# Gated causal cross-attention followed by a top-8 mixture-of-experts feed-forward

A Trainium2 kernel in raw Bass, and a series of changes to it. Each change is traced through the code, then its result is given.

The kernel takes 32 tiles of 128 tokens through layer norm and 16-head causal cross-attention in a software pipeline. In it the tensor engine transposes and multiplies, the scalar engine copies and exponentiates, the vector engine normalises and reduces, and GpSimd masks the scores. Between masks GpSimd scales the expert weights by powers of two and splits them into two fp16 parts. A second phase normalises again, computes the gate and the routing weights, and a third runs 32 steps of gate, up and down products, six chunks each, whose results are added into `ysum`. The last block transposes `ysum` back, adds it to `xs` and stores the rows. Within a block, ordering between engines, and much of it within one engine, is by explicit counting semaphores.

## The inputs

The reference program's inputs, by name, type and shape:

~~~text
x: float32 [64, 64, 256]
ctx_2048: float32 [64, 64, 256]
g_xattn: float32 [1]
g_ffn: float32 [1]
L0_ffn_gate_w: float32 [256, 32]
L0_ffn_w_gate: float32 [32, 256, 96]
L0_ffn_w_up: float32 [32, 256, 96]
L0_ffn_w_down: float32 [32, 96, 256]
~~~

## The kernel

This version passes the check below. Parts that the changes do not touch are left out, as marked.

~~~python
from contextlib import ExitStack
import concourse.bass as bass
from concourse import mybir
P = 128
F32 = mybir.dt.float32
F16 = mybir.dt.float16
BF16 = mybir.dt.bfloat16
I32 = mybir.dt.int32
ALU = mybir.AluOpType
ACT = mybir.ActivationFunctionType
AX = mybir.AxisListType
RMAX = bass.bass_isa.ReduceOp.max
HEADS = 16
TOP_K = 8
EPS = 1e-5
MASKED = -10000.0
EXP_FLOOR = -104.0
def build(nc, x, ctx_in, g_xattn, g_ffn, gate_w, w_gate, w_up, w_down, out):
    B, S, D = x.shape
    E, _, INTER = w_gate.shape
    T = B * S
    NT = T // P
    HD = D // HEADS
    KT = D // P
    CAP = 2 * (T * TOP_K // E)
    G4 = P // 32
    NM = E // G4
    NI = INTER // 32
    NB = 512
    TPB = NB // P
    SLOT = NI * P * KT
# ... lines 32 to 36 left out
    def sbuf(stack, name, shape, dt):
        return stack.enter_context(nc.sbuf_tensor(name, shape, dt))
    def psum(stack, name, shape, dt):
        return stack.enter_context(nc.psum_tensor(name, shape, dt))
    def sem(name):
        return persist.enter_context(nc.semaphore(name))
    with persist:
# ... lines 44 to 61 left out
        wmax_all = sbuf(persist, "wmax_all", [P, 3], F32)
        pow2 = sbuf(persist, "pow2", [P, 3], F32)
        inv2 = sbuf(persist, "inv2", [P, 3], F32)
        inv24 = sbuf(persist, "inv24", [P, 3 * NM], F32)
        wfac = sbuf(persist, "wfac", [P, 1], F32)
        yfac = sbuf(persist, "yfac", [P, 1], F32)
        x_in = [sem(f"x_in{i}") for i in range(4)]
        small_in = sem("small_in")
        w_in = [sem(f"w_in{i}") for i in range(3)]
        zeros_set, masks_set = sem("zeros_set"), sem("masks_set")
        tanh_done = sem("tanh_done")
        stat_step = sem("stat_step")
        sqrt_done = sem("sqrt_done")
        wmax_done, wmax_shared, scale_step = sem("wmax_done"), sem("wmax_shared"), sem("scale_step")
        split_done = sem("split_done")
        def finish_stats(dve, base):
            me, m2e, mo, m2o = (stats[:, :, k] for k in (1, 2, 4, 5))
            count = [base]
            def step(instruction):
                count[0] += 1
                instruction.then_inc(stat_step, 1)
                dve.wait_ge(stat_step, count[0])
# ... lines 84 to 90 left out
            return count[0]
        def finish_rstd(dve, base, which):
            count = [base]
            def step(instruction):
                count[0] += 1
                instruction.then_inc(stat_step, 1)
                dve.wait_ge(stat_step, count[0])
# ... lines 98 to 104 left out
        STATS = 7
        RSTD = 5
        with nc.Block() as block:
            @block.sync
            def _(sp):
                for i in range(4):
                    n = NT // 4
                    sp.dma_start(xs[:, i * n:(i + 1) * n, :],
                                 x_rows[i * n * P:(i + 1) * n * P, :].rearrange("(t p) d -> p t d", p=P)
                                 ).then_inc(x_in[i], 16)
                sp.dma_start(gatew[:, :, :], gate_w.rearrange("(k p) e -> p k e", p=P)).then_inc(small_in, 16)
                for i, g in enumerate((g_xattn, g_ffn)):
                    sp.dma_start(gates[:, i:i + 1], g.rearrange("(a b) -> a b", b=1).to_broadcast([P, 1])
                                 ).then_inc(small_in, 16)
                for n, w in ((0, w_gate), (1, w_up)):
                    at = (1 + n * NM) * SLOT
                    sp.dma_start(wall32[:, at:at + NM * SLOT].rearrange("p (a i) -> p a i", i=INTER),
                                 w.rearrange("e (k p) i -> p (e k) i", p=P)).then_inc(w_in[n], 16)
                at = (1 + 2 * NM) * SLOT
                for q in range(G4):
                    for i in range(NI):
                        sp.dma_start(wall32[32 * q:32 * q + 32, at:at + NM * SLOT].rearrange(
                            "p (m i n) -> p i m n", m=NM, i=NI)[:, i],
                            w_down.rearrange("(m q) (i r) n -> q i r m n", q=G4, r=32)[q, i]).then_inc(w_in[2], 16)
            @block.gpsimd
            def _(pool):
                nc.gpsimd.memset(identf[:, :], 0.0).then_inc(zeros_set, 1)
                nc.gpsimd.memset(identb[:, :], 0.0).then_inc(zeros_set, 1)
                nc.gpsimd.memset(tri[:, :], 1.0).then_inc(zeros_set, 1)
                nc.gpsimd.memset(sel[:, :, :], 0.0).then_inc(zeros_set, 1)
                nc.gpsimd.memset(parity[:, :], 1.0).then_inc(zeros_set, 1)
                nc.gpsimd.memset(onesb[:, :], 1.0).then_inc(zeros_set, 1)
                pool.wait_ge(zeros_set, 6)
                made = [0]
                def mask(v, compare, fill, base, pattern, per_row):
                    nc.gpsimd.affine_select(out=v, in_=v, compare_op=compare, fill=fill, base=base, pattern=pattern,
                                            channel_multiplier=per_row).then_inc(masks_set, 1)
                    made[0] += 1
                    pool.wait_ge(masks_set, made[0])
                for m in (identf, identb):
                    mask(m[:, :], ALU.not_equal, 1.0, 0, [[-1, P]], 1)
                mask(tri[:, :], ALU.is_gt, 0.0, 0, [[1, P]], -1)
                for part in range(3):
                    mask(sel[part * E:(part + 1) * E, :, :].rearrange("p m (q r) -> p m q r", q=G4),
                         ALU.not_equal, 1.0, 0, [[-G4, NM], [-1, G4], [0, 32]], 1)
                for g in range(G4):
                    even, odd = (parity[32 * g:32 * g + 32, h:h + 1] for h in range(2))
                    mask(even, ALU.is_ge, 0.0, HD - 1, [[0, 1]], -1)
                    mask(odd, ALU.is_ge, 0.0, -HD, [[0, 1]], 1)
            @block.vector
            def _(dve):
                for i in range(4):
                    dve.wait_ge(x_in[i], 16)
                    with nc.vector.Fori(i * NT // 4, (i + 1) * NT // 4) as t:
                        nc.vector.bn_stats(stats[:, bass.ds(t, 1), :], xs[:, bass.ds(t, 1), :]).then_inc(stat_step, 1)
                dve.wait_ge(stat_step, NT)
                finish_stats(dve, NT)
                finish_rstd(dve, NT + STATS, 1)
            @block.scalar
            def _(act):
                act.wait_ge(stat_step, NT + STATS)
                nc.scalar.activation(va[:, :], vb[:, :], ACT.Sqrt).then_inc(sqrt_done, 1)
                act.wait_ge(small_in, 48)
                nc.scalar.activation(tanhg[:, :], gates[:, :], ACT.Tanh).then_inc(tanh_done, 1)
                act.wait_ge(tanh_done, 1)
        with ExitStack() as phase:
            cnat = [sbuf(phase, f"cnat{i}", [P, D], F32) for i in range(2)]
# ... lines 172 to 195 left out
            FIRST, LAST = -3, NT + 3
            LOOP = (4, NT - 4)
# ... lines 198 to 205 left out
            def has(j):
                return not isinstance(j, int) or 0 <= j < NT
            def wait(engine, s, count):
                if not isinstance(count, int) or count > 0:
                    engine.wait_ge(s, count)
            def landed(j, b, per):
                return (j - b) * 8 * per + 16 * per
            with nc.Block() as block:
                @block.sync
                def _(sp):
                    def step(n, k):
                        j, b = n + 3, (k + 3) % 2
                        if has(j):
                            wait(sp, tqk_done, j - 1)
                            sp.dma_start(cnat[b][:, :], ctx_rows[bass.ds(j * P, P), :]).then_inc(cnat_in[b], 16)
                        j, b = n, k % 2
                        if has(j):
                            wait(sp, v_done, j - 1)
                            src = ctx_rows[bass.ds(j * P, P), :].rearrange("(b s) d -> s b d", b=2)
                            for half in range(2):
                                sp.dma_start(cdup[b][64 * half:64 * half + 64, :, :], src).then_inc(cdup_in[b], 16)
                    pipeline(nc.sync, step)
                @block.tensor
                def _(pe):
                    def step(n, k):
                        j, b = n + 1, (k + 1) % 2
                        if has(j):
                            wait(pe, ln_done, j + 1)
                            wait(pe, cnat_in[b], landed(j, b, 1))
                            wait(pe, q_done, j)
                            wait(pe, k_done, j)
                            for c in range(KT):
                                nc.tensor.transpose(qk_ps[:, c, :], xn[b][:, c * P:(c + 1) * P], identf[:, :])
                            for c in range(KT):
                                last = nc.tensor.transpose(qk_ps[:, KT + c, :], cnat[b][:, c * P:(c + 1) * P],
                                                           identf[:, :])
                            last.then_inc(tqk_done, 1)
                        j, b = n - 2, k % 2
                        if has(j):
                            wait(pe, exp_done, j + 1)
                            wait(pe, pT_done, j)
                            for c in range(HEADS // 2):
                                last = nc.tensor.transpose(pT_ps[:, c, :], pr[b][:, c * P:(c + 1) * P], identf[:, :])
                            last.then_inc(tp_done, 1)
                        j, b = n, k % 2
                        if has(j):
                            wait(pe, q_done, j + 1)
                            wait(pe, k_done, j + 1)
                            wait(pe, s_copied, j)
                            for c in range(KT):
                                for h in range(2):
                                    for g in range(G4):
                                        rows = slice(32 * g, 32 * g + 32)
                                        last = nc.tensor.matmul(
                                            s_ps[64 * h:64 * h + 64, g, c * P:(c + 1) * P],
                                            qT[b][rows, c, 64 * h:64 * h + 64],
                                            kpair[b][rows, 2 * c + h, :, :].rearrange("p a s -> p (a s)"),
                                            start=True, stop=True)
                            last.then_inc(s_done, 1)
                        j, b = n - 3, (k + 1) % 2
                        if has(j):
                            wait(pe, pT_done, j + 1)
                            wait(pe, v_done, j + 1)
                            wait(pe, att_done, j)
                            for c in range(HEADS // 2):
                                g, half = c // 2, c % 2
                                pair = half * G4 + g
                                for h in range(2):
                                    last = nc.tensor.matmul(
                                        o_ps[64 * h:64 * h + 64, pair * 34:pair * 34 + 34],
                                        pT[b][:, c, 64 * h:64 * h + 64],
                                        vpair[b][:, h, pair, :, :].rearrange("p a d -> p (a d)"),
                                        start=True, stop=True)
                            last.then_inc(pv_done, 1)
                    pipeline(nc.tensor, step)
                @block.scalar
                def _(act):
                    def step(n, k):
                        j, b = n - 2, k % 2
                        if has(j):
                            wait(act, sub_done, j + 1)
                            wait(act, tp_done, j - 1)
                            nc.scalar.activation(pr[b][:, :], sc[b][:, :, :].rearrange("p h s -> p (h s)"),
                                                 ACT.Exp).then_inc(exp_done, 1)
                        j, b = n + 1, (k + 1) % 2
                        if has(j):
                            wait(act, k_done, j + 1)
                            wait(act, s_done, j - 1)
                            nc.scalar.activation(qT[b][:, :, :], qk_ps[:, 0:KT, :], ACT.Copy).then_inc(q_done, 1)
                        j, b = n - 2, k % 2
                        if has(j):
                            wait(act, tp_done, j + 1)
                            wait(act, pv_done, j - 1)
                            nc.scalar.activation(pT[b][:, :, :], pT_ps[:, :, :], ACT.Copy).then_inc(pT_done, 1)
                        j, b = n, k % 2
                        if has(j):
                            wait(act, s_done, j + 1)
                            wait(act, exp_done, j - 1)
                            nc.scalar.activation(sc[b][:, :, :].rearrange("p (g a) s -> p g (a s)", g=G4),
                                                 s_ps[:, :, 0:2 * P], ACT.Copy, scale=HD ** -0.5).then_inc(s_copied, 1)
                    pipeline(nc.scalar, step)
                    act.wait_ge(stat_step, NT + STATS + RSTD + NT + STATS)
                    nc.scalar.activation(va[:, :], vb[:, :], ACT.Sqrt).then_inc(sqrt_done, 1)
                @block.vector
                def _(dve):
# ... lines 311 to 318 left out
                    def step(n, k):
                        j, b = n + 1, (k + 1) % 2
                        if has(j):
                            wait(dve, tqk_done, j + 1)
                            wait(dve, s_done, j - 1)
                            nc.vector.tensor_tensor(
                                kpair[b][:, :, :, :],
                                qk_ps[:, KT:2 * KT, :].rearrange("p c (h s) -> p (c h) s", h=2)[:, :, None, :]
                                .to_broadcast([P, 2 * KT, 2, S]),
                                parity[:, None, :, None].to_broadcast([P, 2 * KT, 2, S]),
                                ALU.mult).then_inc(k_done, 1)
                        j, b = n + 2, k % 2
                        if has(j):
                            wait(dve, tqk_done, j - 1)
                            nc.vector.tensor_scalar(xn[b][:, :], xs[:, bass.ds(j, 1), :], mean[:, bass.ds(j, 1)],
                                                    rstd[:, bass.ds(j, 1)], ALU.subtract, ALU.mult
                                                    ).then_inc(ln_done, 1)
                        j, b = n - 2, k % 2
                        if has(j):
                            wait(dve, cdup_in[b], landed(j, b, 2))
                            wait(dve, pv_done, j - 1)
                            src = cdup[b][:, :, :].rearrange("p h (c a d) -> p h c a d", a=2, d=HD)
                            for half in range(2):
                                rows = slice(64 * half, 64 * half + 64)
                                last = nc.vector.tensor_copy(vpair[b][rows, :, :, half, 0:HD], src[rows, :, :, half, :])
                            last.then_inc(v_done, 1)
                        j, b = n - 1, (k + 1) % 2
                        if has(j):
                            wait(dve, masked, 2 * j + 2)
                            wait(dve, sub_done, j)
                            nc.vector.tensor_reduce(smax[:, :], sc[b][:, :, :], AX.X, ALU.max).then_inc(max_done, 1)
                            wait(dve, max_done, j + 1)
                            nc.vector.tensor_tensor(sc[b][:, :, :], sc[b][:, :, :],
                                                    smax[:, :, None].to_broadcast([P, HEADS, S]),
                                                    ALU.subtract).then_inc(sub_done, 1)
                        j = n - 3
                        if has(j):
                            wait(dve, pv_done, j + 1)
                            wait(dve, x1_done, j)
                            nc.vector.reciprocal(rden[:, :], o_v[:, :, HD]).then_inc(rden_step, 1)
                            wait(dve, rden_step, 2 * j + 1)
                            nc.vector.tensor_scalar(rden[:, :], rden[:, :], tanhg[:, 0:1], None, ALU.mult
                                                    ).then_inc(rden_step, 1)
                            wait(dve, rden_step, 2 * j + 2)
                            nc.vector.tensor_tensor(att[:, :, :], o_v[:, :, 0:HD],
                                                    rden[:, :, None].to_broadcast([P, HEADS, HD]),
                                                    ALU.mult).then_inc(att_done, 1)
                            wait(dve, att_done, j + 1)
                            row = xs[:, bass.ds(j, 1), :]
                            nc.vector.tensor_tensor(row, row, att[:, :, :].rearrange("p h d -> p (h d)")[:, None, :],
                                                    ALU.add).then_inc(x1_done, 1)
                            wait(dve, x1_done, j + 1)
                            nc.vector.bn_stats(stats[:, bass.ds(j, 1), :], row).then_inc(stat_step, 1)
                    SPLIT = 8
# ... lines 373 to 377 left out
                    for i in range(3):
                        at = (1 + i * NM) * SLOT
                        dve.wait_ge(w_in[i], 16 if i < 2 else 16 * G4 * NI)
                        nc.vector.tensor_reduce(wmax[:, i:i + 1], wall32[:, at:at + NM * SLOT], AX.X, ALU.max,
                                                apply_absolute_value=True).then_inc(wmax_done, 1)
                    with nc.vector.Fori(SPLIT, SPLIT + 1, 2) as n:
                        step(n, 0)
                        step(n + 1, 1)
                    dve.wait_ge(wmax_shared, 1)
                    nc.vector.tensor_scalar(pow2[:, :].bitcast(I32), wmax_all[:, :].bitcast(I32), 0x7F800000, None,
                                            ALU.bitwise_and).then_inc(scale_step, 1)
# ... lines 389 to 393 left out
                    nc.vector.tensor_copy(inv24[:, :].rearrange("p (t m) -> p t m", m=NM),
                                          inv2[:, :, None].to_broadcast([P, 3, NM])).then_inc(scale_step, 1)
                    nc.vector.tensor_scalar(wfac[:, :], inv2[:, 0:1], 0.125, None, ALU.mult).then_inc(scale_step, 1)
                    nc.vector.tensor_scalar(yfac[:, :], pow2[:, 0:1], pow2[:, 1:2], pow2[:, 2:3],
# ... lines 398 to 407 left out
                    base = NT + STATS + RSTD + NT
                    dve.wait_ge(stat_step, base)
                    finish_stats(dve, base)
                    finish_rstd(dve, base + STATS, 2)
                @block.gpsimd
                def _(pool):
                    fill = nc.gpsimd.to_reg(MASKED)
                    def mask(j, b):
                        pool.wait_ge(s_copied, j + 1)
                        for half in range(2):
                            v = sc[b][64 * half:64 * half + 64, :, :]
                            nc.gpsimd.affine_select(out=v, in_=v, compare_op=ALU.is_ge, fill=fill, base=0,
                                                    pattern=[[0, HEADS], [-1, S]], channel_multiplier=1
                                                    ).then_inc(masked, 1)
                    def split(k, expand):
                        n = SLOT
                        src = wall32[:, bass.ds((k + 1) * n, n)]
                        nc.gpsimd.tensor_tensor(src, src, inv24[:, bass.ds(k, 1)].to_broadcast([P, n]), ALU.mult
                                                ).then_inc(split_done, 1)
                        pool.wait_ge(split_done, 3 * k + 1)
                        for part in range(2):
                            for half in range(KT if expand else 1):
                                if expand:
                                    s = src.rearrange("p (q c i r) -> p c i q r", q=G4, c=KT, i=NI)[:, half]
                                    hi, lo = (wall[:, bass.ds((2 * k + a) * n + half * NI * P, NI * P)].rearrange(
                                        "p (i q r) -> p i q r", i=NI, q=G4) for a in range(2))
                                else:
                                    s = src
                                    hi, lo = (wall[:, bass.ds((2 * k + a) * n, n)] for a in range(2))
                                if part == 0:
                                    last = nc.gpsimd.tensor_copy(hi, s)
                                else:
                                    last = nc.gpsimd.tensor_tensor(lo, s, hi, ALU.subtract)
                            last.then_inc(split_done, 1)
                            pool.wait_ge(split_done, 3 * k + 2 + part)
                    AFTER = NT - 3 * NM
                    with nc.gpsimd.Fori(0, AFTER - 1, 2) as j:
                        mask(j, 0)
                        mask(j + 1, 1)
                    pool.wait_ge(wmax_done, 3)
                    pool.wait_ge(masked, 2 * AFTER)
                    nc.gpsimd.partition_all_reduce(wmax_all[:, :], wmax[:, :], P, RMAX).then_inc(wmax_shared, 1)
                    pool.wait_ge(wmax_shared, 1)
                    mask(AFTER, 0)
                    mask(AFTER + 1, 1)
                    mask(AFTER + 2, 0)
                    mask(AFTER + 3, 1)
                    pool.wait_ge(scale_step, 4)
                    pool.wait_ge(masked, 2 * (AFTER + 4))
                    with nc.gpsimd.Fori(0, 2 * NM - 1, 2) as k:
                        split(k, True)
                        mask(k + AFTER + 4, 0)
                        pool.wait_ge(masked, 2 * (k + AFTER + 5))
                        split(k + 1, True)
                        mask(k + AFTER + 5, 1)
                        pool.wait_ge(masked, 2 * (k + AFTER + 6))
                    with nc.gpsimd.Fori(2 * NM, 3 * NM - 5, 2) as k:
                        split(k, False)
                        mask(k + AFTER + 4, 0)
                        pool.wait_ge(masked, 2 * (k + AFTER + 5))
                        split(k + 1, False)
                        mask(k + AFTER + 5, 1)
                        pool.wait_ge(masked, 2 * (k + AFTER + 6))
                    with nc.gpsimd.Fori(3 * NM - 4, 3 * NM) as k:
                        split(k, False)
        late = ExitStack()
        with late:
            xh = sbuf(late, "xh", [P, KT, T], F16)
            xl = sbuf(late, "xl", [P, KT, T], F16)
            wT = sbuf(late, "wT", [3 * E, T], BF16)
            with ExitStack() as phase:
                xn2 = [sbuf(phase, f"xn2_{i}", [P, D], F32) for i in range(2)]
# ... lines 480 to 503 left out
                with nc.Block() as block:
# ... lines 505 to 526 left out
                        def step(instruction):
                            count[0] += 1
                            instruction.then_inc(r_step, 1)
                            dve.wait_ge(r_step, count[0])
                        def over_e(v):
                            return v[:, :, None].to_broadcast([P, NT, E])
# ... lines 533 to 564 left out
                    def _(pe):
                        def transpose(t, b):
                            wait(pe, n2_done, t + 1)
                            wait(pe, f_done, t - 1)
                            wait(pe, lo_done, t - 1)
                            for c in range(KT):
                                last = nc.tensor.transpose(x_ps[b][:, c * P:(c + 1) * P],
                                                           xn2[b][:, c * P:(c + 1) * P], identf[:, :])
                            last.then_inc(t2_done, 1)
                        def gate(t, b):
                            wait(pe, f_done, t + 1)
                            for c in range(KT):
                                last = nc.tensor.matmul(lg_ps[:, bass.ds(t, 1), :], xTf[b][:, c, :], gatew[:, c, :],
                                                        start=(c == 0), stop=(c == KT - 1))
                            last.then_inc(lg_done, 1)
                        transpose(0, 0)
                        with nc.tensor.Fori(0, NT - 3, 2) as t:
                            transpose(t + 1, 1)
                            gate(t, 0)
                            transpose(t + 2, 0)
                            gate(t + 1, 1)
                        transpose(NT - 1, 1)
                        gate(NT - 2, 0)
                        gate(NT - 1, 1)
                        pe.wait_ge(r_step, 6)
                        pe.wait_ge(cum_done, NT)
                        half = NT // 2
                        for i in range(2):
                            at = slice(i * half, (i + 1) * half)
                            nc.tensor.matmul(pos_ps[:, at, :], tri[:, :], mk[:, at, :], start=True, stop=False)
                            last = nc.tensor.matmul(pos_ps[:, at, :], onesb[:, :], cum[:, at, :],
                                                    start=False, stop=True)
                        last.then_inc(pos_done, 1)
                        pe.wait_ge(w3_done, 1)
                        for i in range(4):
                            if i >= 2:
                                pe.wait_ge(wt_copied, i - 1)
                            for t in range(8):
                                last = nc.tensor.transpose(
                                    wT_ps[0:3 * E, i % 2, t * P:(t + 1) * P],
                                    w3[:, i * 8 + t, :, :].rearrange("p a e -> p (a e)"), identb[:, :])
                            last.then_inc(wt_done, 1)
                    @block.scalar
                    def _(act):
                        def copies(t, b):
                            wait(act, t2_done, t + 1)
                            wait(act, lg_done, t - 1)
                            src = x_ps[b][:, 0:KT * P].rearrange("p (c n) -> p c n", c=KT)
                            nc.scalar.activation(xTf[b][:, :, :], src, ACT.Copy).then_inc(f_done, 1)
                            nc.scalar.activation(xh[:, :, bass.ds(t * P, P)], src, ACT.Copy).then_inc(hi_done, 1)
                        by_two(nc.scalar, copies)
                        act.wait_ge(r_step, 3)
                        nc.scalar.activation(ex[:, :, :], lg[:, :, :], ACT.Exp).then_inc(e_done, 1)
                    @block.gpsimd
                    def _(pool):
                        nc.gpsimd.memset(cum[:, 0, :], 0.0).then_inc(cum_done, 1)
                        pool.wait_ge(r_step, 6)
                        for t in range(1, NT):
                            pool.wait_ge(cum_done, t)
                            nc.gpsimd.tensor_tensor(cum[:, t, :], cum[:, t - 1, :], mk[:, t - 1, :], ALU.add
                                                    ).then_inc(cum_done, 1)
            with ExitStack() as phase:
                NS = (T // NB) * (NM // 2)
                SPB = NM // 2
                CH = 2 * NI
# ... lines 630 to 634 left out
                hh = [sbuf(phase, f"hh{i}", [P, NB], F16) for i in range(NI)]
                hl = [sbuf(phase, f"hl{i}", [P, NB], F16) for i in range(NI)]
                g_ps = [psum(phase, f"g_ps{i}", [P, NB], F32) for i in range(2)]
                u_ps = [psum(phase, f"u_ps{i}", [P, NB], F32) for i in range(2)]
                b_ps = psum(phase, "b_ps", [P, NB], F32)
                f_ps = psum(phase, "f_ps", [P, NB], F32)
                y_ps = psum(phase, "y_ps", [P, KT, NB], F32)
                gu_done, silu_done, wb_made, wb_copied, sgw_done = (sem(n) for n in (
                    "gu_done", "silu_done", "wb_made", "wb_copied", "sgw_done"))
                h_done, hh_done, hl_done, down_done, y_added, y_zero = (sem(n) for n in (
                    "h_done", "hh_done", "hl_done", "down_done", "y_added", "y_zero"))
                yt_done, ft_done, fin_done, stored = sem("yt_done"), sem("ft_done"), sem("fin_done"), sem("stored")
                def over_steps(engine, step, start, end):
                    with engine.Fori(start, end) as s:
                        step(s)
                def block_of(s):
                    return s // SPB if isinstance(s, int) else nc.s_assert_within(
                        s >> 2, 0, T // NB - 1, skip_runtime_bounds_check_because="the loop ends at NS")
                def pair_of(s):
                    return s % SPB if isinstance(s, int) else nc.s_assert_within(
                        s & 3, 0, SPB - 1, skip_runtime_bounds_check_because="the loop ends at NS")
                with nc.Block() as block:
                    @block.tensor
                    def _(pe):
# ... lines 659 to 664 left out
                        def gate_up(s, j):
                            c = CH * s + j
                            wait(pe, silu_done, c - 1)
                            wait(pe, h_done, c - 1)
                            tok = block_of(s) * NB
                            for n, dst in ((0, g_ps), (1, u_ps)):
                                base = (pair_of(s) * 2 + (n * NM + j // NI)) * (2 * SLOT) + (j % NI) * P
                                terms = [(part, xp, half) for half in range(KT) for part, xp in
                                         ((0, xh), (0, xl), (1, xh))]
                                for i, (part, xp, half) in enumerate(terms):
                                    last = nc.tensor.matmul(
                                        dst[j % 2][:, :], wall[:, bass.ds(base + part * SLOT + half * NI * P, P)],
                                        xp[:, half, bass.ds(tok, NB)], start=(i == 0), stop=(i == len(terms) - 1))
                            last.then_inc(gu_done, 1)
                        def down(s, j):
                            c = CH * s + j
                            wait(pe, hl_done, c + 1)
                            if j == 0:
                                wait(pe, y_added, s)
                            base = (pair_of(s) * 2 + (2 * NM + j // NI)) * (2 * SLOT) + (j % NI) * D
                            for half in range(KT):
                                for i, (part, hp) in enumerate(((0, hh), (0, hl), (1, hh))):
                                    last = nc.tensor.matmul(
                                        y_ps[:, half, :], wall[:, bass.ds(base + part * SLOT + half * P, P)],
                                        hp[j % NI][:, :], start=(j == 0 and i == 0), stop=(j == CH - 1 and i == 2))
                            last.then_inc(down_done, 1)
                        def step(s):
                            gate_up(s, 2)
                            down(s, 0)
                            spread(s, 1)
                            gate_up(s, 3)
                            down(s, 1)
                            gate_up(s, 4)
                            down(s, 2)
                            gate_up(s, 5)
                            down(s, 3)
# ... lines 701 to 713 left out
                    @block.scalar
                    def _(act):
                        def copy_wb(s, a):
                            wait(act, wb_made, 2 * s + a + 1)
                            wait(act, sgw_done, CH * (s - 1) + NI * (a + 1))
                            nc.scalar.activation(wb[a][:, :], b_ps[:, :], ACT.Copy).then_inc(wb_copied, 1)
                        def silu(s, j):
                            c = CH * s + j
                            wait(act, gu_done, c + 1)
                            wait(act, h_done, c - 1)
                            nc.scalar.activation(sg[j % 2][:, :], g_ps[j % 2][:, :], ACT.Silu, scale=pow2[:, 0:1]
                                                 ).then_inc(silu_done, 1)
                        def hi(s, j):
                            c = CH * s + j
                            wait(act, h_done, c + 1)
                            wait(act, down_done, c - 2)
                            nc.scalar.activation(hh[j % NI][:, :], hf[j % 2][:, :], ACT.Copy).then_inc(hh_done, 1)
                        def step(s, first=False):
                            for j in range(CH):
                                if j % NI == 0:
                                    copy_wb(s, j // NI)
                                silu(s, j)
                                if j:
                                    hi(s, j - 1)
                            hi(s, CH - 1)
                        step(0)
                        over_steps(nc.scalar, step, 1, NS)
                    @block.gpsimd
                    def _(pool):
                        nc.gpsimd.memset(ysum[:, :, :], 0.0).then_inc(y_zero, 1)
                        def step(s):
                            for j in range(CH):
                                c = CH * s + j
                                pool.wait_ge(silu_done, c + 1)
                                if j % NI == 0:
                                    pool.wait_ge(wb_copied, 2 * s + j // NI + 1)
                                nc.gpsimd.tensor_tensor(sg[j % 2][:, :], sg[j % 2][:, :], wb[j // NI][:, :], ALU.mult
                                                        ).then_inc(sgw_done, 1)
                        over_steps(nc.gpsimd, step, 0, NS)
                    @block.vector
                    def _(dve):
                        dve.wait_ge(y_zero, 1)
                        def hidden(s, j):
                            c = CH * s + j
                            wait(dve, sgw_done, c + 1)
                            wait(dve, hl_done, c - 1)
                            nc.vector.tensor_tensor(hf[j % 2][:, :], sg[j % 2][:, :], u_ps[j % 2][:, :], ALU.mult
                                                    ).then_inc(h_done, 1)
                        def lo(s, j):
                            c = CH * s + j
                            wait(dve, hh_done, c + 1)
                            wait(dve, down_done, c - 2)
                            nc.vector.tensor_tensor(hl[j % NI][:, :], hf[j % 2][:, :], hh[j % NI][:, :], ALU.subtract
                                                    ).then_inc(hl_done, 1)
                        def add(s):
                            wait(dve, down_done, CH * (s + 1))
                            wait(dve, y_added, s)
                            v = ysum[:, :, bass.ds(block_of(s) * NB, NB)]
                            nc.vector.tensor_tensor(v, v, y_ps[:, :, :], ALU.add).then_inc(y_added, 1)
                        def step(s, before):
                            hidden(s, 0)
                            lo(s, 0)
                            hidden(s, 1)
                            lo(s, 1)
                            if before:
                                add(s - 1)
                            for j in range(2, CH):
                                hidden(s, j)
                                lo(s, j)
                        step(0, False)
                        with nc.vector.Fori(1, NS) as s:
                            step(s, True)
                        add(NS - 1)
                        dve.wait_ge(y_added, NS)
                with nc.Block() as block:
                    @block.scalar
                    def _(act):
                        def step(t, b):
                            wait(act, ft_done, t - 1)
                            nc.scalar.activation(yt[b][:, :, :], ysum[:, :, bass.ds(t * P, P)], ACT.Copy
                                                 ).then_inc(yt_done, 1)
                        by_two(nc.scalar, step)
                    @block.tensor
                    def _(pe):
                        def step(t, b):
                            wait(pe, yt_done, t + 1)
                            wait(pe, fin_done, t - 1)
                            for c in range(KT):
                                last = nc.tensor.transpose(g_ps[b][:, c * P:(c + 1) * P],
                                                           yt[b][:, c, :], identf[:, :])
                            last.then_inc(ft_done, 1)
                        by_two(nc.tensor, step)
                    @block.vector
                    def _(dve):
                        def step(t, b):
                            wait(dve, ft_done, t + 1)
                            row = xs[:, bass.ds(t, 1), :]
                            nc.vector.scalar_tensor_tensor(row, g_ps[b][:, 0:D][:, None, :], yfac[:, 0:1], row,
                                                           ALU.mult, ALU.add).then_inc(fin_done, 1)
                        by_two(nc.vector, step)
                    @block.sync
                    def _(sp):
                        n = 4
                        with nc.sync.Fori(0, NT // n) as i:
                            sp.wait_ge(fin_done, i * n + n)
                            sp.dma_start(out_rows[bass.ds(i * (n * P), n * P), :].rearrange("(t p) d -> p t d", p=P),
                                         xs[:, bass.ds(i * n, n), :]).then_inc(stored, 16)
                        sp.wait_ge(stored, 16 * (NT // n))
_INS = ['x', 'ctx_2048', 'g_xattn', 'g_ffn', 'L0_ffn_gate_w', 'L0_ffn_w_gate', 'L0_ffn_w_up', 'L0_ffn_w_down']
def kernel(**inputs):
# ... lines 824 to 829 left out
    for name in _INS:
        a = _np.ascontiguousarray(inputs[name])
        arrays[f"in_{name}_dram"] = a
        args.append(nc.dram_tensor(f"in_{name}_dram", a.shape, _mybir.dt.from_np(a.dtype), kind="ExternalInput").ap())
    args.append(nc.dram_tensor("out_0_dram", arrays["in_x_dram"].shape, _mybir.dt.float32, kind="ExternalOutput").ap())
# ... lines 835 to 838 left out
~~~

## The check

Each version is built for the chip and then run in the instruction-level simulator with its race detector on. The run must end, and the outputs must be finite and agree with the reference within bounds. A version can fail by a data race (a PSUM bank conflict among them), a semaphore race, a deadlock, NaN or inf, wrong values, a read of memory that it has not written, or a refusal by the build. The simulator fills memory that was never written with NaN and refuses most reads of bytes that still belong to an earlier tile.

## Change 1, to the kernel above

~~~diff
--- before.py
+++ after.py
@@ -578,7 +578,11 @@
                                                         start=(c == 0), stop=(c == KT - 1))
                             last.then_inc(lg_done, 1)
                         transpose(0, 0)
-                        with nc.tensor.Fori(0, NT - 3, 2) as t:
+                        transpose(1, 1)
+                        gate(0, 0)
+                        transpose(2, 0)
+                        gate(1, 1)
+                        with nc.tensor.Fori(2, NT - 3, 2) as t:
                             transpose(t + 1, 1)
                             gate(t, 0)
                             transpose(t + 2, 0)
@@ -641,8 +645,8 @@
                 y_ps = psum(phase, "y_ps", [P, KT, NB], F32)
                 gu_done, silu_done, wb_made, wb_copied, sgw_done = (sem(n) for n in (
                     "gu_done", "silu_done", "wb_made", "wb_copied", "sgw_done"))
-                h_done, hh_done, hl_done, down_done, y_added, y_zero = (sem(n) for n in (
-                    "h_done", "hh_done", "hl_done", "down_done", "y_added", "y_zero"))
+                h_done, hh_done, hl_done, down_done, y_added = (sem(n) for n in (
+                    "h_done", "hh_done", "hl_done", "down_done", "y_added"))
                 yt_done, ft_done, fin_done, stored = sem("yt_done"), sem("ft_done"), sem("fin_done"), sem("stored")
                 def over_steps(engine, step, start, end):
                     with engine.Fori(start, end) as s:
@@ -680,7 +684,7 @@
                             c = CH * s + j
                             wait(pe, hl_done, c + 1)
                             if j == 0:
-                                wait(pe, y_added, s)
+                                wait(pe, y_added, s + 1)
                             base = (pair_of(s) * 2 + (2 * NM + j // NI)) * (2 * SLOT) + (j % NI) * D
                             for half in range(KT):
                                 for i, (part, hp) in enumerate(((0, hh), (0, hl), (1, hh))):
@@ -740,7 +744,7 @@
                         over_steps(nc.scalar, step, 1, NS)
                     @block.gpsimd
                     def _(pool):
-                        nc.gpsimd.memset(ysum[:, :, :], 0.0).then_inc(y_zero, 1)
+                        nc.gpsimd.memset(ysum[:, :, :], 0.0).then_inc(y_added, 1)
                         def step(s):
                             for j in range(CH):
                                 c = CH * s + j
@@ -752,7 +756,6 @@
                         over_steps(nc.gpsimd, step, 0, NS)
                     @block.vector
                     def _(dve):
-                        dve.wait_ge(y_zero, 1)
                         def hidden(s, j):
                             c = CH * s + j
                             wait(dve, sgw_done, c + 1)
~~~

The change peels the first round off the tensor engine's `transpose`/`gate` loop, and has the `ysum` memset signal `y_added` instead of `y_zero`, with only `down`'s wait raised by one. Two things are to be checked: whether the last `add` into `ysum` is ordered before the next block's reads given `dve.wait_ge(y_added, NS)`, and whether the memset is ordered before `add(0)`.

`y_added` now counts one increment from the memset and one from each of the 32 `add` calls (`NS` = 32). `dve.wait_ge(y_added, NS)` is therefore met with `add(31)` possibly still running. That call writes tokens 3584–4095 of `ysum`, which the scalar engine reads from its step t = 28 on, behind `wait(act, ft_done, t - 1)`. Twenty-seven increments of `ft_done` include a tensor-engine step with t of at least 26, which passed `wait(pe, fin_done, t - 1)`. So 25 vector instructions queued behind `add(31)` had completed. They stand behind `add(31)` in a strict FIFO queue, so their completion covers `add(31)` too, and the last sum is in place.

`add(0)` waits for `down_done` at 6, and `down(0, 0)` waits for `y_added` at 1. No `add` can have run by then, so that 1 is the memset's, and the memset precedes `add(0)` through the tensor engine. `hidden` and `lo` never touch `ysum`. For later steps the wait on `y_added` at s inside `add(s)` covers one `add` fewer than before, but its `down_done` count includes `down(s, 0)`, which waited for `y_added` at s + 1, so `add(s - 1)` has finished.

The peeled round makes the same `transpose` and `gate` calls in the same order.

Verdict: it passes the check.

Result: the version passed the check.

## Change 2, on top of change 1

~~~diff
--- before.py
+++ after.py
@@ -645,8 +645,8 @@
                 y_ps = psum(phase, "y_ps", [P, KT, NB], F32)
                 gu_done, silu_done, wb_made, wb_copied, sgw_done = (sem(n) for n in (
                     "gu_done", "silu_done", "wb_made", "wb_copied", "sgw_done"))
-                h_done, hh_done, hl_done, down_done, y_added = (sem(n) for n in (
-                    "h_done", "hh_done", "hl_done", "down_done", "y_added"))
+                h_done, hh_done, hl_done, down_done, y_added, y_zero = (sem(n) for n in (
+                    "h_done", "hh_done", "hl_done", "down_done", "y_added", "y_zero"))
                 yt_done, ft_done, fin_done, stored = sem("yt_done"), sem("ft_done"), sem("fin_done"), sem("stored")
                 def over_steps(engine, step, start, end):
                     with engine.Fori(start, end) as s:
@@ -770,7 +770,7 @@
                                                     ).then_inc(hl_done, 1)
                         def add(s):
                             wait(dve, down_done, CH * (s + 1))
-                            wait(dve, y_added, s)
+                            wait(dve, y_added, s + 1)
                             v = ysum[:, :, bass.ds(block_of(s) * NB, NB)]
                             nc.vector.tensor_tensor(v, v, y_ps[:, :, :], ALU.add).then_inc(y_added, 1)
                         def step(s, before):
@@ -787,7 +787,7 @@
                         with nc.vector.Fori(1, NS) as s:
                             step(s, True)
                         add(NS - 1)
-                        dve.wait_ge(y_added, NS)
+                        dve.wait_ge(y_added, NS + 1)
                 with nc.Block() as block:
                     @block.scalar
                     def _(act):
~~~

The change raises the vector engine's two waits on `y_added` by one, in `add` and after `add(NS - 1)`, and declares a semaphore `y_zero` that nothing uses. Two things are to be checked: whether `y_added` always reaches `s + 1` before `add(s)` and `NS + 1` at the end, and whether the waits of `add` and `down` on `y_added` and `down_done` form no cycle.

`y_added` receives one increment from the memset and one from each `add`, 33 in all with `NS` = 32. Before the raised wait, `add(s)` waits for `down_done` at `CH * (s + 1)`, six per step. No `down` of step s + 1 can supply any of these, because `down(s + 1, 0)` waits for `y_added` at s + 2, which needs `add(s)` itself. The count therefore includes `down(s, 0)`, which passed `wait(pe, y_added, s + 1)`. The raised wait in `add` is already met whenever it is reached. At the end the 33rd increment is that of `add(NS - 1)`, so the final wait ends when the last sum is written.

Followed backwards, `down(s, 0)` needs `add(s - 1)`, and that needs the six `down` calls of step s - 1 and the earlier `add` calls. Each such round lowers s by one. The chain stops at `down(0, 0)`, which of these semaphores needs only the memset's increment. The memset is GpSimd's first instruction in the block, with no wait before it, so no cycle forms. `y_zero` is neither incremented nor waited on and can block nothing.

Verdict: it passes the check.

Result: the version passed the check.

## Change 3, to the kernel above

~~~diff
--- before.py
+++ after.py
@@ -345,7 +345,6 @@
                         j, b = n - 1, (k + 1) % 2
                         if has(j):
                             wait(dve, masked, 2 * j + 2)
-                            wait(dve, sub_done, j)
                             nc.vector.tensor_reduce(smax[:, :], sc[b][:, :, :], AX.X, ALU.max).then_inc(max_done, 1)
                             wait(dve, max_done, j + 1)
                             nc.vector.tensor_tensor(sc[b][:, :, :], sc[b][:, :, :],
@@ -354,7 +353,6 @@
                         j = n - 3
                         if has(j):
                             wait(dve, pv_done, j + 1)
-                            wait(dve, x1_done, j)
                             nc.vector.reciprocal(rden[:, :], o_v[:, :, HD]).then_inc(rden_step, 1)
                             wait(dve, rden_step, 2 * j + 1)
                             nc.vector.tensor_scalar(rden[:, :], rden[:, :], tanhg[:, 0:1], None, ALU.mult
@@ -447,7 +445,6 @@
                     pool.wait_ge(wmax_done, 3)
                     pool.wait_ge(masked, 2 * AFTER)
                     nc.gpsimd.partition_all_reduce(wmax_all[:, :], wmax[:, :], P, RMAX).then_inc(wmax_shared, 1)
-                    pool.wait_ge(wmax_shared, 1)
                     mask(AFTER, 0)
                     mask(AFTER + 1, 1)
                     mask(AFTER + 2, 0)
~~~

The change removes three waits: on `sub_done` before the `tensor_reduce` into `smax`, on `x1_done` before the `reciprocal` into `rden`, and on `wmax_shared` after `partition_all_reduce`. Two things are to be checked: whether the previous tile's subtraction has finished reading `smax` before `tensor_reduce` overwrites it, and whether every reader of `wmax_all` is still ordered behind `partition_all_reduce`.

`smax` is one buffer for all tiles. Step 1 of the vector engine reduces tile 0 into it, waits for `max_done` and issues the subtraction that reads it; step 2 reduces tile 1 into it. The `j = n - 3` block of step 1 is skipped. Before its reduction, step 2 issues the `kpair` multiply, `xn` and two `vpair` copies. Their `tqk_done` at 4 needs `ln_done` at 4 and `k_done` at 3, both from vector instructions before the subtraction. `masked` at 4 needs `s_copied` at 2, whose `exp_done` count is 0. No wait covers tile 0's subtraction, so the write of `smax` races with its read. On a chip four instructions of a strict FIFO queue stand between, so harm is unlikely; the check requires the wait.

`dve.wait_ge(wmax_shared, 1)` still precedes the read of `wmax_all`, so its readers are ordered. A second fault is that `mask(AFTER, 0)` follows the 128-row reduction unwaited, and its half starting at row 64 gives rows to other Q7 cores. It stands behind `masked` at 16, so the `smax` race is met first.

Verdict: it fails with a data race.

Result: the version failed with a data race.

~~~text
RaceCondition: Single-core race (core 0)
WRITE(smax) without proper synchronization with prior op READ(smax) which is DVE instruction #63, but this WRITE is only synchronized with DVE instructions through #62.
Prior Instruction I-1092 : DVE TensorTensor wait:S[max_done]>=1 out=[dt.float32@sc0_set:[[1024, 128], [1, 1024]]] in=[dt.float32@sc0_set:[[1024, 128], [1, 1024]], dt.float32@smax_set:[[16, 128], [1, 16], [0, 64]]] op=AluOpType.subtract  update:S[sub_done]++1
Current Instruction I-1102 : DVE TensorReduce wait:S[masked]>=4 out=[dt.float32@smax_set:[[16, 128], [1, 16]]] in=[dt.float32@sc1_set:[[1024, 128], [64, 16], [1, 64]]] op=AluOpType.max axis=AxisListType.X  update:S[max_done]++1
~~~

## Change 4, to the kernel above

~~~diff
--- before.py
+++ after.py
@@ -453,7 +453,6 @@
                     mask(AFTER + 2, 0)
                     mask(AFTER + 3, 1)
                     pool.wait_ge(scale_step, 4)
-                    pool.wait_ge(masked, 2 * (AFTER + 4))
                     with nc.gpsimd.Fori(0, 2 * NM - 1, 2) as k:
                         split(k, True)
                         mask(k + AFTER + 4, 0)
~~~

The change removes the GpSimd engine's wait for `masked` to reach `2 * (AFTER + 4)` just before the first loop that calls `split`. Two things are to be checked: whether the first `split` touches no bytes that the preceding `mask` calls on `sc` may still be using, and whether the vector engine's wait for `masked` at `2 * j + 2` still guarantees both halves of `sc[b]`.

`split(0, True)` works on `wall32`, `inv24` and `wall`, while the `mask` calls before it read and write `sc[0]` and `sc[1]`, so no byte is shared. Each half of a mask adds one to `masked` on completion, and every Q7 core runs its instructions in order. The count `2 * j + 2` therefore still stands for both halves of tile j.

What decides is which core serves which rows. The cores take an instruction's rows in sixteens from its first row. `AFTER` is 32 - 24 = 8, so `mask(AFTER + 3, 1)` is tile 11; its second half starts at row 64 and gives rows 64–79 to core 0. The 128-row multiply in `split` gives them to core 4.

That mask's `s_copied` at 12 needs `exp_done` at 10, hence `sub_done` at 10 and `masked` at 20, which covers tiles up to 9. `scale_step` at 4 adds only the vector engine's own wait for `masked` at 18. The Trainium skill's page on GPSIMD says consecutive Pool instructions are no barrier between cores. Core 4 may read rows 64–79 while core 0 still does, which can corrupt data or hang the engine.

Verdict: it fails with a data race.

Result: the version failed with a data race.

~~~text
RaceCondition: Serialization hazard (Pool instruction with Q7 core 0 reading SBUF partitions 64-79 then Pool instruction with Q7 core 4 reading SBUF partitions 64-79): the earlier instruction is Pool instruction #51 and engine Pool is only synchronized with Pool instructions through #47 when the current instruction issues; two Q7 cores both reading, or both writing, the same 16 SBUF partitions at the same time can corrupt data and hang the Pool engine (seen on trn2 hardware). Make the Pool engine wait for the earlier instruction's completion before it issues the current one.
Earlier instruction:
[cut]
~~~

## Change 5, to the kernel above

~~~diff
--- before.py
+++ after.py
@@ -289,7 +289,7 @@
                                                  ACT.Exp).then_inc(exp_done, 1)
                         j, b = n + 1, (k + 1) % 2
                         if has(j):
-                            wait(act, k_done, j + 1)
+                            wait(act, tqk_done, j + 1)
                             wait(act, s_done, j - 1)
                             nc.scalar.activation(qT[b][:, :, :], qk_ps[:, 0:KT, :], ACT.Copy).then_inc(q_done, 1)
                         j, b = n - 2, k % 2
~~~

The change makes the scalar engine's copy from `qk_ps` to `qT[b]` wait on `tqk_done` instead of `k_done`. Two things are to be checked: whether the scalar and vector engines' reads of `qk_ps` are kept from accessing one PSUM bank at the same time, and whether the next transposes overwrite `qk_ps` only after both reads have finished.

`qk_ps` holds 2 × `KT` = 4 groups of 128 fp32 columns, 2,048 bytes per partition, which is exactly one PSUM bank. The scalar engine reads groups 0 and 1 into `qT[b]`, and the vector engine reads groups 2 and 3 into `kpair[b]`, both over all 128 partitions. Both now wait for `tqk_done` at j + 1, so one increment releases both. The scalar engine's other wait, `s_done` at j - 1, concerns the scores of tile j - 2. Its preceding `Exp` waits for a subtraction that the vector engine issues one step before this `kpair` multiply. Nothing orders the two reads, from tile 0 on. The columns are disjoint, but the Trainium skill's page on PSUM says two engines on one bank and quadrant collide, reads included: the run ends with an error status and the reads can return wrong data.

The next tile's transposes wait for `q_done` and `k_done`, each at j, and each read increments its own semaphore on completion. Overwriting is therefore still held back until both reads are done. The collision between the reads remains.

Verdict: it fails with a data race.

Result: the version failed with a data race.

~~~text
PsumBankConflict: PSUM bank conflict (core 0): Activation READ(qk_ps) and the earlier DVE READ(qk_ps) both use PSUM bank 0, partitions 0-31, and nothing orders them: the earlier instruction is DVE instruction #56 and engine Activation is only synchronized with DVE instructions through #55. Two engines may not access one 2048-byte PSUM bank within the same 32-partition quadrant at the same time, reads included and whether or not their bytes overlap (here partitions 0-127 on DVE and 0-127 on Activation): the bank is one single-ported RAM per partition and the hardware does not arbitrate. On trn2 the NEFF runs to completion and NRT reports TRAINIUM_NC_ERROR_TYPE_PSUM_COLLISION (NRT_EXEC_COMPLETED_WITH_ERR, code 1004), a colliding read can return corrupted data and a colliding Activation or DVE write is mostly dropped; measured for every pairing of a PE write, an Activation read or write and a DVE read or write in one block, clean across quadrants and across banks. Order the two with a semaphore wait, or put them on different banks. (neuron-cc's scheduler fences such pairs, in a pass concourse does not run; Tile serializes the accesses to each PSUM bank.)
[cut]
~~~

## Change 6, to the kernel above

~~~diff
--- before.py
+++ after.py
@@ -354,7 +354,6 @@
                         j = n - 3
                         if has(j):
                             wait(dve, pv_done, j + 1)
-                            wait(dve, x1_done, j)
                             nc.vector.reciprocal(rden[:, :], o_v[:, :, HD]).then_inc(rden_step, 1)
                             wait(dve, rden_step, 2 * j + 1)
                             nc.vector.tensor_scalar(rden[:, :], rden[:, :], tanhg[:, 0:1], None, ALU.mult
~~~

The change removes the vector engine's wait on `x1_done` that stood before the `reciprocal` into `rden`. Two things are to be checked: whether the previous tile's addition has finished reading `att` before the next multiply overwrites it, and whether the previous tile's multiply has finished reading `rden` before `reciprocal` overwrites it.

`att` is written by the multiply that increments `att_done` and read by the addition that increments `x1_done`. In the block for tile j - 1, that addition is followed by `wait(dve, x1_done, j + 1)`, which for that tile means a count of j, and only then by `bn_stats`. The removed line asked for the same count j one step later on the same engine. The vector engine has therefore already seen the addition of tile j - 1 complete before it reaches tile j's `reciprocal`, and tile j's multiply stands later still. For tile 0 the removed count was 0 and held nothing back.

`rden` is read by the same multiply. In tile j - 1's block `wait(dve, att_done, j + 1)` stands between the multiply and the addition, and for that tile it means `att_done` at j. The multiply has thus finished reading `rden` before the addition is issued, a whole step before the next `reciprocal`. Inside the block `rden_step` at 2j + 1 and 2j + 2 still orders `reciprocal`, scaling and multiply. `pv_done` at j + 1 still guards the read of `o_v`.

Verdict: it passes the check.

Result: the version passed the check.
